# A change to a kernel

A Trainium2 kernel in Tile. Each change is traced through the code before it is run; then its result is given, and at the end why.

## The kernel

This version passes the check below. Lines that stand in the diff are not repeated here, as marked.

~~~python
from contextlib import ExitStack, contextmanager
import concourse.bass as bass
import concourse.tile as tile
from concourse import mybir
from concourse.masks import make_identity
from concourse._compat import with_exitstack
F32 = mybir.dt.float32
AF = mybir.ActivationFunctionType
ALU = mybir.AluOpType
PSUM = bass.MemoryType.PSUM
DRAM = bass.MemoryType.DRAM
P1, P2, P7, P3, P4, P5, P6 = range(7)
@with_exitstack
def kernel_body(
    ctx: ExitStack,
    tc: tile.TileContext,
    x: bass.AP,
    wq_t: bass.AP,
    wk_t: bass.AP,
    wv_t: bass.AP,
    wo_t: bass.AP,
    wup_t: bass.AP,
    wgate_t: bass.AP,
    wdown_t: bass.AP,
    cols: bass.AP,
    bo: bass.AP,
    wscale_dp: bass.AP,
    out: bass.AP,
):
    nc = tc.nc
    P = 128
    B, L, D = x.shape
    FF = wup_t.shape[1]
    KD = D // P
# ... lines 35 to 49 stand in the diff
    dram = ctx.enter_context(tc.tile_pool(name="dram", bufs=1, space=DRAM))
    @contextmanager
    def background(behind=150):
        at = tc.cur_priority
        tc.cur_priority = at + behind
        yield
        tc.cur_priority = at
    cols_sb = const.tile([P, cols.shape[1]], F32, tag="cols", name="cols_sb")
    offs = {}
    at = 0
    for name, n in (
        ("bq", KD), ("bk", KD), ("bv", KD), ("su_ug", KD),
        ("su_dp", NF), ("w_up", NF), ("w_gate", NF),
    ):
        offs[name] = at
        at += n
    def col(name, i, n=1):
        return cols_sb[:, offs[name] + i : offs[name] + i + n]
    bo_c = const.tile([P, KD], F32, tag="bo_c", name="bo_c")
    wsc_c = const.tile([P, KD], F32, tag="wsc_c", name="wsc_c")
    ident = const.tile([P, P], F32, tag="ident", name="ident")
    had = const.tile([P, P], F32, tag="had", name="had")
    ones = const.tile([P, 1], F32, tag="ones", name="ones")
    su_ug = const.tile([P, KD], F32, tag="su_ug", name="su_ug")
    su_dp = const.tile([P, NF], F32, tag="su_dp", name="su_dp")
    def load_x(b, t=None, parts=1):
        if t is None:
            t = xin.tile([P, NT, D], F32, tag="x", name=f"x_{b}")
        n = NT // parts
        for i in range(0, NT, n):
            nc.sync.dma_start(
                t[:, i : i + n], x[b, i * P : (i + n) * P, :].rearrange("(n p) d -> p n d", p=P)
            )
        return t
    def layernorm(b, xt, parts=1):
        n = NT // parts
        for i in range(0, NT, n):
            mv = small.tile([P, n, 2], F32, tag="mv", name=f"mv_{b}_{i}")
            for t in range(n):
                st = small.tile([P, 6], F32, tag="st", name=f"st_{b}_{i}_{t}")
                nc.vector.bn_stats(st, xt[:, i + t, :])
                nc.vector.bn_aggr(mv[:, t, :], st)
            rstd = small.tile([P, n], F32, tag="rstd", name=f"rstd_{b}_{i}")
            nc.vector.tensor_scalar(rstd, mv[:, :, 1], EPS, None, ALU.add)
            nc.scalar.activation(rstd, rstd, AF.Sqrt)
            nc.vector.reciprocal(rstd, rstd)
            for t in range(n):
                nc.vector.tensor_scalar(
                    xt[:, i + t, :], xt[:, i + t, :], mv[:, t, 0:1], rstd[:, t : t + 1],
                    ALU.subtract, ALU.mult,
                )
    def transposed(b, xt, xo):
        s = b % 2
        for t in range(NT):
# ... lines 104 to 123 stand in the diff
        eng.tensor_tensor(o[..., P4, :], o[..., P2, :], o[..., P6, :], ALU.subtract)
        eng.tensor_tensor(o[..., P7, :], o[..., P3, :], o[..., P7, :], ALU.subtract)
    def encode_weights(eng, w):
        eng.tensor_tensor(w[:, :, P5, :], w[:, :, P7, :], w[:, :, P4, :], ALU.add)
        eng.tensor_tensor(w[:, :, P6, :], w[:, :, P5, :], w[:, :, P1, :], ALU.subtract)
        eng.tensor_tensor(w[:, :, P3, :], w[:, :, P2, :], w[:, :, P6, :], ALU.subtract)
        eng.tensor_tensor(w[:, :, P7, :], w[:, :, P1, :], w[:, :, P7, :], ALU.subtract)
    kept = {}
    def new_w(name):
        return wpool.tile([P, 2, 7, P], F32, tag="w", name=f"w_{name}")
    def keep_w(name, w):
        d = dram.tile([P, 2 * 7 * P], F32, tag=f"d_{name}", name=f"d_{name}")
        nc.sync.dma_start(d, w.rearrange("p j s e -> p (j s e)"))
        kept[name] = d
        return w
    def stream_w(name):
# ... lines 140 to 176 stand in the diff
                nc.scalar.copy(s, p)
            else:
# ... lines 179 to 339 stand in the diff
        s = src.rearrange("p (a t h) e -> p a t (h e)", t=2, h=h)
        d = dst.rearrange("p (a t h) e -> p a t (h e)", t=2, h=h)
# ... lines 342 to 349 stand in the diff
                r[:, :, a * P : (a + 1) * P], src[:, c0 : c0 + P].rearrange("(c p) e -> p c e", p=P)
            )
        butterfly(nc.vector, r2, r, 2)
        butterfly(nc.vector, r, r2, 1)
        w = new_w(f"{name}_{f}")
        for b in range(2):
            p = ps.tile([P, 2, 2, P], F32, tag="t", name=f"pw_{name}_{f}_{b}")
            tc.keep_in_program_order(
                nc.tensor.matmul(
                    p.rearrange("p j a e -> p (j a e)"), had,
                    r[:, 2 * b : 2 * b + 2].rearrange("p c e -> p (c e)"), start=True, stop=True,
                )
            )
            for j in range(2):
                place = (slice(P1, P7 + 1, 2), slice(P2, P4 + 1, 3))[b]
                nc.scalar.activation(
                    w[:, j, place, :], p[:, j], AF.Copy, scale=su_ug[:, 2 * b + j : 2 * b + j + 1]
                )
# ... lines 368 to 376 stand in the diff
        butterfly(nc.vector, r2, r, 2)
        butterfly(nc.vector, r, r2, 1)
        return r
    def fold_down(o, r):
        for a in range(NF // 4):
            p = ps.tile([P, 4, P], F32, tag="t", name=f"pwd_{o}_{a}")
            tc.keep_in_program_order(
                nc.tensor.matmul(
                    p.rearrange("p c e -> p (c e)"), had,
                    r[:, 4 * a : 4 * a + 4].rearrange("p c e -> p (c e)"), start=True, stop=True,
                )
            )
            for c in range(4):
                nc.scalar.activation(
                    r[:, 4 * a + c], p[:, c], AF.Copy, scale=su_dp[:, 4 * a + c : 4 * a + c + 1]
                )
        nc.sync.dma_start(wd_f[:, o * P : (o + 1) * P].rearrange("(c p) e -> p c e", p=P), r)
    sources = {"q": wq_t, "k": wk_t, "v": wv_t, "o": wo_t}
    def first_w(m, g):
        if m == "gate":
            return folded_w(m, wgate_t, g)
# ... lines 398 to 417 stand in the diff
            p, m, g = queue.pop(0)
            ahead.append(((m, g), (first_w if p == 0 else later_w)(m, g)))
    def get_w(m, g):
        ask(3 if m == "down" or len(queue) < later else 2)
        key, w = ahead.pop(0)
# ... lines 423 to 429 stand in the diff
    nc.scalar.dma_start(wsc_c, wscale_dp.rearrange("(c p) -> p c", p=P))
    make_identity(nc, ident)
    had2 = const.tile([P, P], F32, tag="had2", name="had2")
    src = ident
    for i in range(7):
        dst = had if i % 2 == 0 else had2
        s = src.rearrange("p (a t h) -> p a t h", t=2, h=1 << i)
        d = dst.rearrange("p (a t h) -> p a t h", t=2, h=1 << i)
# ... lines 438 to 444 stand in the diff
    nc.vector.memset(ones, 1.0)
# ... lines 446 to 485 stand in the diff
    import concourse.bacc as bacc
    from concourse.bass_utils import run_bass_kernel_spmd
    a = {k[3:]: np.asarray(v) for k, v in inputs.items()}
    def columns(v):
        return v.reshape(-1, 128).T
    laid = {
        "x": a["attn_x"],
        "wq_t": a["attn_Wq"].T,
        "wk_t": a["attn_Wk"].T,
        "wv_t": a["attn_Wv"].T,
        "wo_t": a["attn_Wo"].T,
        "wup_t": a["ffn_W_up"].T,
        "wgate_t": a["ffn_W_gate"].T,
        "wdown_t": a["ffn_W_down"].T,
        "cols": np.concatenate(
            [
                columns(a[n])
                for n in (
                    "attn_bq", "attn_bk", "attn_bv", "ffn_SU_ug", "ffn_SU_dp", "ffn_Wscale_ug",
                )
            ],
            axis=1,
        ),
        "bo": a["attn_bo"],
        "wscale_dp": a["ffn_Wscale_dp"],
    }
    nc = bacc.Bacc("TRN2", target_bir_lowering=False, num_devices=1)
    arrays, args = {}, []
    for name, v in laid.items():
        v = np.ascontiguousarray(v)
        arrays[f"in_{name}_dram"] = v
        args.append(
            nc.dram_tensor(f"in_{name}_dram", v.shape, mybir.dt.from_np(v.dtype), kind="ExternalInput").ap()
        )
    args.append(nc.dram_tensor("out_0_dram", _OUT, F32, kind="ExternalOutput").ap())
    with tile.TileContext(nc) as tc:
        kernel_body(tc, *args)
    r = run_bass_kernel_spmd(nc, [arrays], core_ids=[0])
    return r.results[0]["out_0_dram"]
~~~

## The check

Each version is built for the chip and then run in the instruction-level simulator with its race detector on. The run must end, and the outputs must be finite and agree with the reference within bounds. A version can fail by a data race, a semaphore race, a deadlock, NaN or inf, wrong values, a read of memory that it has not written, or a refusal by the build. The simulator fills memory that was never written with NaN and refuses most reads of bytes that still belong to an earlier tile. Tile gives a tile its slot at its first write; tiles of one tag take their slots in the order in which the code first writes them, while other ready work may be reordered; a deadlock over slots is found when the kernel is built.

## Change 1, to the kernel above

~~~diff
--- before.py
+++ after.py
@@ -35,15 +35,16 @@
     NT = L // P
     NF = FF // P
     NG = NF // 2
+    NU = NG // 2
+    H = L // 2
     EPS = 1e-5
     QSCALE = 32 ** -0.5
     const = ctx.enter_context(tc.tile_pool(name="const", bufs=1))
     xop = ctx.enter_context(tc.tile_pool(name="xop", bufs=1))
-    hop = ctx.enter_context(tc.tile_pool(name="hop", bufs=4))
+    hop = ctx.enter_context(tc.tile_pool(name="hop", bufs=2))
     wpool = ctx.enter_context(tc.tile_pool(name="wpool", bufs=4))
     xin = ctx.enter_context(tc.tile_pool(name="xin", bufs=1))
-    keep = ctx.enter_context(tc.tile_pool(name="keep", bufs=1))
-    t4 = ctx.enter_context(tc.tile_pool(name="t4", bufs=8))
+    t8 = ctx.enter_context(tc.tile_pool(name="t8", bufs=6))
     snap = ctx.enter_context(tc.tile_pool(name="snap", bufs=6))
     small = ctx.enter_context(tc.tile_pool(name="small", bufs=2))
     ps = ctx.enter_context(tc.tile_pool(name="ps", bufs=2, space=PSUM))
@@ -104,20 +105,25 @@
             pt = ps.tile([P, KD, P], F32, tag="t", name=f"pt_{b}_{t}")
             for c in range(KD):
                 nc.tensor.transpose(pt[:, c, :], xt[:, t, c * P : (c + 1) * P], ident)
-            o = xo[:, :, :, t * P : (t + 1) * P]
+            q = 2 * (t // 2)
+            o = xo[:, :, q : q + 2, t % 2 * P : t % 2 * P + P]
             if s == 0:
-                nc.scalar.copy(
-                    o[:, :, P1 : P2 + 1].rearrange("p j h t -> p h j t"),
-                    pt.rearrange("p (h j) t -> p h j t", h=2),
-                )
+                nc.scalar.copy(o[:, P1 : P2 + 1], pt.rearrange("p (h j) t -> p h j t", h=2))
             else:
                 b12, b22 = pt[:, 0:2], pt[:, 2:4]
-                nc.scalar.copy(o[:, :, P3], b22)
-                nc.vector.tensor_tensor(o[:, :, P5], b12, o[:, :, P1], ALU.subtract)
-                nc.vector.tensor_tensor(o[:, :, P6], b22, o[:, :, P5], ALU.subtract)
-                nc.vector.tensor_tensor(o[:, :, P7], o[:, :, P3], b12, ALU.subtract)
+                nc.scalar.copy(o[:, P3], b22)
+                nc.vector.tensor_tensor(o[:, P5], b12, o[:, P1], ALU.subtract)
+                nc.vector.tensor_tensor(o[:, P6], b22, o[:, P5], ALU.subtract)
+                nc.vector.tensor_tensor(o[:, P7], o[:, P3], b12, ALU.subtract)
         if s == 1:
-            nc.vector.tensor_tensor(xo[:, :, P4], xo[:, :, P2], xo[:, :, P6], ALU.subtract)
+            o = xo[:, :, 0:4]
+            nc.vector.tensor_tensor(o[:, P4], o[:, P2], o[:, P6], ALU.subtract)
+    def inner_tokens(xo):
+        nc.vector.tensor_tensor(xo[:, :, P5], xo[:, :, P7], xo[:, :, P1], ALU.subtract)
+        nc.vector.tensor_tensor(xo[:, :, P6], xo[:, :, P3], xo[:, :, P5], ALU.subtract)
+        nc.vector.tensor_tensor(xo[:, :, P4], xo[:, :, P2], xo[:, :, P6], ALU.subtract)
+    def inner_t3(xo, i):
+        nc.vector.tensor_tensor(xo[:, i, P7], xo[:, i, P3], xo[:, i, P7], ALU.subtract)
     def encode_tokens(eng, o):
         eng.tensor_tensor(o[..., P5, :], o[..., P7, :], o[..., P1, :], ALU.subtract)
         eng.tensor_tensor(o[..., P6, :], o[..., P3, :], o[..., P5, :], ALU.subtract)
@@ -140,37 +146,54 @@
         w = new_w(name)
         nc.sync.dma_start(w.rearrange("p j s e -> p (j s e)"), kept[name])
         return w
-    def raw_w(name, src, r0, dr, c0, dc, eng):
+    def raw_w(name, src, n0, dn, step, c0, dc, eng):
         w = new_w(name)
         for a in range(2):
+            tiles = src[:, c0 + a * dc : c0 + a * dc + P].rearrange("(n p) e -> p n e", p=P)
             for b in range(2):
+                n = n0 + b * dn
                 place = (P1, P2, P7, P4)[2 * a + b]
-                nc.sync.dma_start(
-                    w[:, :, place, :],
-                    src[r0 + b * dr : r0 + b * dr + 2 * P, c0 + a * dc : c0 + a * dc + P].rearrange(
-                        "(j p) e -> p j e", p=P
-                    ),
-                )
+                nc.sync.dma_start(w[:, :, place, :], tiles[:, n : n + step + 1 : step])
         encode_weights(eng, w)
         return keep_w(name, w)
-    tail = []
-    def step():
-        if tail:
-            tail.pop(0)()
-    def flush():
-        while tail:
-            step()
-    def group(name, ws, os, dst, then, bias=(None, None), late=False, at_x=None, add=False, done=None):
+    def inner_w(u, i):
+        w = xin.tile([P, 2, 7, P], F32, tag="x", name=f"w2_{u}_{i}")
+        for lane, m in enumerate(("gate", "up")):
+            for a in range(2):
+                d = kept[f"{m}_{u + a * NU}"][:, :].rearrange("p (j s e) -> p j s e", j=2, s=7)
+                place = (slice(P1, P2 + 1), slice(P7, P4 + 1, 2))[a]
+                nc.sync.dma_start(w[:, lane, place, :], d[:, :, i, :])
+        encode_weights(nc.vector, w)
+        keep_w(f"gu_{u}_{i}", w)
+    agenda = []
+    now = [0, 0]
+    def at(place, fn):
+        agenda.append((now[0] + place, now[1], fn))
+        now[1] += 1
+    def advance(n):
+        now[0] += n
+        while agenda and min(agenda)[0] < now[0]:
+            step = min(agenda, key=lambda e: e[:2])
+            agenda.remove(step)
+            step[2]()
+    def drain():
+        advance(max([0] + [e[0] + 1 - now[0] for e in agenda]))
+    def bank(tag, name, n):
+        return ps.tile([P, n, L // n], F32, tag=tag, bufs={"px": 3, "py": 1, "pz": 2}[tag], name=f"{tag}_{name}")
+    def group(name, ws, rhs, dst, then, bias=(None, None), early=None, at_x=None, add=False, done=None):
         n = len(ws)
+        u = n / 2
         def product(p, i, first, ks=None):
             for k in ks or range(n):
+                r = rhs(k, i)
                 nc.tensor.matmul(
-                    p, ws[k][:, i, :], os[k][:, i, :],
+                    p.rearrange("p a t -> p (a t)") if len(r.shape) == 2 else p, ws[k][:, i, :], r,
                     start=(first and k == 0), stop=(k == n - 1), skip_group_check=True,
                 )
-        def snapshot(p, what, i):
+        def snapshot(what, i):
             s = snap.tile([P, L], F32, tag="s", name=f"{what}_{name}")
             b = bias[min(i, 1)]
+            p = px.rearrange("p a t -> p (a t)")
             if add:
                 nc.vector.tensor_tensor(s, p, dst[i], ALU.add)
             elif b is None:
@@ -179,161 +202,278 @@
                 nc.scalar.activation(s, p, AF.Identity, bias=b)
             return s
         def output(i, s, p):
-            nc.vector.tensor_tensor(dst[i], s, p, ALU.add)
+            nc.vector.tensor_tensor(dst[i], s, p.rearrange("p a t -> p (a t)"), ALU.add)
             if done:
                 done(i)
-        px = ps.tile([P, L], F32, tag="px", name=f"px_{name}")
-        py = ps.tile([P, L], F32, tag="py", name=f"py_{name}")
-        pz = ps.tile([P, L], F32, tag="pz", name=f"pz_{name}")
-        if late:
-            product(px, P1, True, range(n - 1))
-            step()
-            product(py, P2, True, range(n - 1))
-            flush()
-            product(px, P1, True, range(n - 1, n))
-            product(py, P2, True, range(n - 1, n))
-        else:
-            product(px, P1, True)
+        px, py, pz = (bank(t, name, 2) for t in ("px", "py", "pz"))
+        sums = {}
+        def p1(ks=None):
+            product(px, P1, True, ks)
+            if ks is None or n - 1 in ks:
+                sums["a"] = snapshot("sa", 0)
+        def p2():
             product(py, P2, True)
-            step()
-        sa = snapshot(px, "sa", 0)
-        output(0, sa, py)
-        product(px, P6, False)
-        flush()
-        sb = snapshot(px, "sb", 1)
-        product(pz, P7, True)
-        product(px, P5, False)
-        sc = snapshot(px, "sc", 2)
-        output(2, sc, pz)
-        def last_x():
+            output(0, sums["a"], py)
+        def p6():
+            product(px, P6, False)
+            sums["b"] = snapshot("sb", 1)
+        def p7(ks=None):
+            product(pz, P7, True, ks)
+        def p5():
+            product(px, P5, False)
+            sums["c"] = snapshot("sc", 2)
+            output(2, sums["c"], pz)
+        def p3():
             product(px, P3, False)
             if at_x:
-                at_x(px)
-        def last_z():
+                at_x(px.rearrange("p a t -> p (a t)"))
+        def p4():
             product(pz, P4, False)
-            output(1, sb, pz)
+            output(1, sums["b"], pz)
             if then:
-                then(px)
-        tail.extend((last_x, last_z))
+                then(px.rearrange("p a t -> p (a t)"))
+        if early:
+            a, b = range(early), range(early, n)
+            at(0, lambda: p1(a))
+            at(u, lambda: p7(a))
+            at(u, lambda: p1(b))
+            at(u, lambda: p7(b))
+            at(2 * u, p6)
+            at(3 * u, p2)
+            at(4 * u, p5)
+        else:
+            at(0, p1)
+            at(u, p2)
+            at(3 * u, p6)
+            at(5 * u, p7)
+            at(6 * u, p5)
+        at(9 * u, p3)
+        at(11 * u, p4)
+        advance(7 * u)
+    def block_product(name, w, x, out, add, done):
+        px, py, pz = (bank(t, name, 2) for t in ("px", "py", "pz"))
+        sums = {}
+        def product(p, i, first):
+            for lane in range(2):
+                nc.tensor.matmul(
+                    p[:, lane], w[:, lane, i, :], x[:, i, :],
+                    start=(first and lane == 0), stop=True, skip_group_check=True,
+                )
+        def read(what, m, q):
+            s = snap.tile([P, 2, H], F32, tag="s", name=f"{what}_{name}")
+            if add is None:
+                nc.scalar.copy(s, px)
+            else:
+                nc.vector.tensor_tensor(s, px, add[:, m, :, q], ALU.add)
+            return s
+        def p1():
+            product(px, P1, True)
+            sums["a"] = read("sa", 0, 0)
+        def p2():
+            product(py, P2, True)
+            nc.vector.tensor_tensor(out[:, 0, :, 0], sums["a"], py, ALU.add)
+        def p7():
+            product(pz, P7, True)
+        def p6():
+            product(px, P6, False)
+            sums["b"] = read("sb", 1, 0)
+        def p5():
+            product(px, P5, False)
+            sums["c"] = read("sc", 1, 1)
+            nc.vector.tensor_tensor(out[:, 1, :, 1], sums["c"], pz, ALU.add)
+        def p3():
+            product(px, P3, False)
+            if add is None:
+                nc.scalar.copy(out[:, 0, :, 1], px)
+            else:
+                nc.vector.tensor_tensor(out[:, 0, :, 1], px, add[:, 0, :, 1], ALU.add)
+        def p4():
+            product(pz, P4, False)
+            nc.vector.tensor_tensor(out[:, 1, :, 0], sums["b"], pz, ALU.add)
+            if done:
+                done()
+        for place, fn in ((0, p1), (2, p2), (3, p7), (4, p6), (8, p5), (12, p3), (13, p4)):
+            at(place, fn)
+        advance(7)
+    def x_rhs(xo):
+        return lambda k, i: xo[:, i, k : k + 3 : 2, :]
     def attention(p, xo, get_w, between):
-        xs = [xo[:, 0], xo[:, 1]]
-        cos = []
+        co = hop.tile([P, 2, 7, L], F32, tag="h", name=f"co_{p}")
         n = iter(range(6))
         def project(m, g, then):
             w = get_w(m, g)
-            lo = t4.tile([P, 2, L], F32, tag="t", name=f"{m}lo_{p}_{g}")
-            hi = t4.tile([P, 2, L], F32, tag="t", name=f"{m}hi_{p}_{g}")
+            r = t8.tile([P, 2, 2, L], F32, tag="t", name=f"{m}_{p}_{g}")
             b = (col("b" + m, g), col("b" + m, g + 2))
             def whole(px):
-                nc.scalar.activation(lo[:, 1], px, AF.Identity, bias=b[0])
-                then((lo, hi))
-            group(f"{m}_{p}_{g}", [w[:, 0], w[:, 1]], xs, (lo[:, 0], hi[:, 0], hi[:, 1]), whole, b)
+                nc.scalar.activation(r[:, 0, 1], px, AF.Identity, bias=b[0])
+                then(r)
+            group(
+                f"{m}_{p}_{g}", [w[:, 0], w[:, 1]], x_rhs(xo),
+                (r[:, 0, 0], r[:, 1, 0], r[:, 1, 1]), whole, b,
+            )
             between(next(n))
-        def elu_plus_one(t, name):
-            neg = t4.tile([P, 2, L], F32, tag="t", name=f"neg_{name}")
-            nc.vector.tensor_scalar(neg, t, 0.0, None, ALU.min)
-            nc.scalar.activation(neg, neg, AF.Exp)
-            nc.vector.scalar_tensor_tensor(t, t, 0.0, neg, ALU.max, ALU.add)
+        def elu_plus_one(r, name):
+            neg = t8.tile([P, 2, 2, L], F32, tag="t", name=f"neg_{name}")
+            for h in range(2):
+                nc.vector.tensor_scalar(neg[:, h], r[:, h], 0.0, None, ALU.min)
+                nc.scalar.activation(neg[:, h], neg[:, h], AF.Exp)
+                nc.vector.scalar_tensor_tensor(r[:, h], r[:, h], 0.0, neg[:, h], ALU.max, ALU.add)
         def heads(g):
-            co = hop.tile([P, 7, L], F32, tag="h", name=f"co_{p}_{g}")
-            cos.append(co)
             phi = {}
-            def with_k(ks):
-                phi["k"] = ks
+            def with_k(k):
+                phi["k"] = k
+                elu_plus_one(k, f"k_{p}_{g}")
+            def with_v(v):
+                k = phi["k"]
                 for h in range(2):
-                    elu_plus_one(ks[h], f"k_{p}_{g}_{h}")
-            def with_v(vs):
-                ks = phi["k"]
-                for h in range(2):
-                    nc.gpsimd.tensor_tensor(vs[h], vs[h], ks[h], ALU.mult)
+                    nc.gpsimd.tensor_tensor(v[:, h], v[:, h], k[:, h], ALU.mult)
                     for s in range(2):
                         nc.vector.tensor_tensor_scan(
-                            ks[h][:, s], ones.to_broadcast([P, L]), vs[h][:, s], 0.0, ALU.mult, ALU.add
+                            k[:, h, s], ones.to_broadcast([P, L]), v[:, h, s], 0.0, ALU.mult, ALU.add
                         )
-            def with_q(qs):
-                ks = phi["k"]
+            def with_q(q):
+                k = phi["k"]
+                elu_plus_one(q, f"q_{p}_{g}")
                 for h in range(2):
-                    elu_plus_one(qs[h], f"q_{p}_{g}_{h}")
                     nc.vector.scalar_tensor_tensor(
-                        co[:, h : h + 3 : 2, :], ks[h], QSCALE, qs[h], ALU.mult, ALU.mult
+                        co[:, g, h : h + 3 : 2, :], k[:, h], QSCALE, q[:, h], ALU.mult, ALU.mult
                     )
-                encode_tokens(nc.gpsimd, co)
+                encode_tokens(nc.gpsimd, co[:, g])
             project("k", g, with_k)
             project("v", g, with_v)
             project("q", g, with_q)
         for g in range(2):
             heads(g)
-        return cos
-    def project_out(p, co, get_w, s_sb):
+        return co
+    def put_by(name, t):
+        d = dram.tile([P, 4 * L], F32, tag=f"d_{name}", name=f"d_{name}")
+        nc.sync.dma_start(d, t.rearrange("p o s t -> p (o s t)"))
+        kept[name] = d
+    def fetch(name):
+        t = t8.tile([P, 2, 2, L], F32, tag="t", name=name)
+        nc.sync.dma_start(t.rearrange("p o s t -> p (o s t)"), kept[name])
+        return t
+    def project_out(p, co, get_w):
         def out_tiles(g):
             w = get_w("o", g)
             b = (bo_c[:, g : g + 1], bo_c[:, g + 2 : g + 3])
+            r = t8.tile([P, 2, 2, L], F32, tag="t", name=f"o_{p}_{g}")
+            def whole(px):
+                nc.scalar.activation(r[:, 0, 1], px, AF.Identity, bias=b[0])
+                put_by(f"s_{p}_{g}", r)
             group(
-                f"o_{p}_{g}", [w[:, 0], w[:, 1]], co,
-                (s_sb[:, g, 0], s_sb[:, g + 2, 0], s_sb[:, g + 2, 1]),
-                lambda px: nc.scalar.activation(s_sb[:, g, 1], px, AF.Identity, bias=b[0]), b,
+                f"o_{p}_{g}", [w[:, 0], w[:, 1]], lambda k, i: co[:, k, i, :],
+                (r[:, 0, 0], r[:, 1, 0], r[:, 1, 1]), whole, b,
             )
         for g in range(2):
             out_tiles(g)
-    def hidden(p, f, xo, get_w):
-        xs = [xo[:, 0], xo[:, 1]]
+    def hidden(p, f, xo, ho, get_w):
         w = get_w("gate", f)
-        lo = t4.tile([P, 2, L], F32, tag="t", name=f"glo_{p}_{f}")
-        hi = t4.tile([P, 2, L], F32, tag="t", name=f"ghi_{p}_{f}")
+        g = t8.tile([P, 2, 2, L], F32, tag="t", name=f"g_{p}_{f}")
         def with_gate(px):
-            nc.scalar.activation(lo[:, 0], lo[:, 0], AF.Silu, scale=col("w_gate", f))
-            nc.scalar.activation(lo[:, 1], px, AF.Silu, scale=col("w_gate", f))
-            nc.scalar.activation(hi, hi, AF.Silu, scale=col("w_gate", f + NG))
-        group(f"gate_{p}_{f}", [w[:, 0], w[:, 1]], xs, (lo[:, 0], hi[:, 0], hi[:, 1]), with_gate)
+            nc.scalar.activation(g[:, 0, 0], g[:, 0, 0], AF.Silu, scale=col("w_gate", f))
+            nc.scalar.activation(g[:, 0, 1], px, AF.Silu, scale=col("w_gate", f))
+            nc.scalar.activation(g[:, 1], g[:, 1], AF.Silu, scale=col("w_gate", f + NG))
+        group(
+            f"gate_{p}_{f}", [w[:, 0], w[:, 1]], x_rhs(xo),
+            (g[:, 0, 0], g[:, 1, 0], g[:, 1, 1]), with_gate,
+        )
         w = get_w("up", f)
-        ulo = t4.tile([P, 1, L], F32, tag="u", bufs=2, name=f"ulo_{p}_{f}")
-        uhi = t4.tile([P, 2, L], F32, tag="t", name=f"uhi_{p}_{f}")
-        ho = hop.tile([P, 7, L], F32, tag="h", name=f"ho_{p}_{f}")
+        r = t8.tile([P, 2, 2, L], F32, tag="t", name=f"u_{p}_{f}")
         def with_up(px):
-            nc.gpsimd.tensor_tensor(ho[:, P1], lo[:, 0], ulo[:, 0], ALU.mult)
-            nc.vector.tensor_tensor(ho[:, P7], lo[:, 1], px, ALU.mult)
-            nc.gpsimd.tensor_tensor(ho[:, P2 : P3 + 1 : 2], hi, uhi, ALU.mult)
+            nc.gpsimd.tensor_tensor(ho[:, P1], g[:, 0, 0], r[:, 0, 0], ALU.mult)
+            nc.vector.tensor_tensor(ho[:, P7], g[:, 0, 1], px, ALU.mult)
+            nc.gpsimd.tensor_tensor(ho[:, P2 : P3 + 1 : 2], g[:, 1], r[:, 1], ALU.mult)
             encode_tokens(nc.gpsimd, ho)
-        group(f"up_{p}_{f}", [w[:, 0], w[:, 1]], xs, (ulo[:, 0], uhi[:, 0], uhi[:, 1]), with_up)
-        return ho
-    def down(p, half, hos, get_w, s_sb, d_sb):
+        group(
+            f"up_{p}_{f}", [w[:, 0], w[:, 1]], x_rhs(xo),
+            (r[:, 0, 0], r[:, 1, 0], r[:, 1, 1]), with_up,
+        )
+    def hidden_unit(p, u, xo, ho, get_w, last):
+        def new(name):
+            return t8.tile([P, 2, 2, 2, H], F32, tag="t", name=f"{name}_{p}_{u}")
+        def outer(i, out, add=None, done=None):
+            w = get_w("gu", (u, i))
+            block_product(f"gu_{p}_{u}_{i}", w, xo[:, i], out, add, done)
+        def whole(t, lane):
+            return t[:, :, lane].rearrange("p m q t -> p m (q t)")
+        def sub(eng, c, a, b):
+            eng.tensor_tensor(ho[:, :, c], ho[:, :, a], ho[:, :, b], ALU.subtract)
+        def gated(t, a, s, eng):
+            g = whole(t, 0)
+            for m in range(2):
+                nc.scalar.activation(g[:, m], g[:, m], AF.Silu, scale=col("w_gate", u + m * NU + a * NG))
+            eng.tensor_tensor(ho[:, :, (P1, P7, P2, P3)[2 * a + s]], g, whole(t, 1), ALU.mult)
+        eng = nc.vector if last else nc.gpsimd
+        ra, rv, ru1 = new("a"), new("v"), new("u1")
+        rest = {}
+        def with_u1():
+            rest["u3"] = r = new("u3")
+            for m in range(2):
+                nc.gpsimd.tensor_tensor(r[:, m], ru1[:, m], rv[:, m], ALU.add)
+        def with_r():
+            for m in range(2):
+                nc.gpsimd.tensor_tensor(rv[:, m], rv[:, m], rr[:, m], ALU.add)
+            gated(rv, 1, 1, nc.gpsimd)
+        def with_c12():
+            gated(rest["u3"], 0, 1, eng)
+            sub(eng, P5, P7, P1)
+            sub(eng, P6, P3, P5)
+            sub(eng, P7, P3, P7)
+        def with_c21():
+            gated(ru1, 1, 0, eng)
+            sub(eng, P4, P2, P6)
+        outer(P1, ra)
+        outer(P5, rv)
+        outer(P6, ru1, ra, with_u1)
+        outer(P2, ra, ra, lambda: gated(ra, 0, 0, nc.gpsimd))
+        rr = new("r")
+        outer(P7, rr, ru1, with_r)
+        while "u3" not in rest:
+            advance(1)
+        outer(P3, rest["u3"], rest["u3"], with_c12)
+        outer(P4, ru1, rr, with_c21)
+    def down(p, half, hos, get_w, ds, ss):
         def out_tiles(g):
             ws = [get_w("down", (g, 2 * half + k)) for k in range(2)]
             wl = [ws[k // 2][:, k % 2] for k in range(4)]
-            places = ((g, 0), (g + 2, 0), (g + 2, 1))
+            places = ((0, 0), (1, 0), (1, 1))
             eng = (nc.gpsimd, nc.vector)[g]
+            if half:
+                d, r = ds[g], ss[g]
+            else:
+                d = t8.tile([P, 2, 2, L], F32, tag="t", name=f"dn_{p}_{g}")
             def gated(o, s):
-                nc.scalar.activation(d_sb[:, o, s], d_sb[:, o, s], AF.Silu, scale=wsc_c[:, o : o + 1])
-                eng.tensor_tensor(s_sb[:, o, s], s_sb[:, o, s], d_sb[:, o, s], ALU.mult)
+                nc.scalar.activation(
+                    d[:, o, s], d[:, o, s], AF.Silu, scale=wsc_c[:, g + 2 * o : g + 2 * o + 1]
+                )
+                eng.tensor_tensor(r[:, o, s], r[:, o, s], d[:, o, s], ALU.mult)
             def at_x(px):
                 if half == 0:
-                    nc.scalar.copy(d_sb[:, g, 1], px)
+                    nc.scalar.copy(d[:, 0, 1], px)
                 else:
-                    nc.vector.tensor_tensor(d_sb[:, g, 1], d_sb[:, g, 1], px, ALU.add)
-                    gated(g, 1)
+                    nc.vector.tensor_tensor(d[:, 0, 1], d[:, 0, 1], px, ALU.add)
+                    gated(0, 1)
             group(
-                f"dn_{p}_{half}_{g}", wl, hos, [d_sb[:, o, s] for o, s in places], None,
-                late=(g == 0), at_x=at_x, add=(half == 1), done=(lambda i: gated(*places[i])) if half else None,
+                f"dn_{p}_{half}_{g}", wl, lambda k, i: hos[k // 2][:, k % 2, i, :],
+                [d[:, o, s] for o, s in places],
+                None if half else (lambda px: put_by(f"d_{p}_{g}", d)),
+                early=(None if g else 3 if p == 0 else 2), at_x=at_x, add=(half == 1),
+                done=(lambda i: gated(*places[i])) if half else None,
             )
         for g in range(2):
             out_tiles(g)
-    def load_y(p):
-        ys = {}
-        for s in (1, 0):
-            for h in range(NT // 2):
-                y = t4.tile([P, 2, D], F32, tag="t", name=f"y_{p}_{s}_{h}")
-                nc.sync.dma_start(
-                    y, x[2 * p + s, 2 * h * P : 2 * (h + 1) * P, :].rearrange("(n p) d -> p n d", p=P)
-                )
-                ys[s, h] = y
-        return ys
-    def finish(p, s_sb, ys):
+    def load_y(p, s):
+        y = t8.tile([P, NT, D], F32, tag="t", name=f"y_{p}_{s}")
+        nc.sync.dma_start(y, x[2 * p + s].rearrange("(n p) d -> p n d", p=P))
+        return y
+    def finish(p, ss, ys):
         for s in (1, 0):
             for t in range(NT):
-                y = ys[s, t // 2][:, t % 2]
+                y = ys[s][:, t]
                 pt = ps.tile([P, KD, P], F32, tag="t", name=f"po_{p}_{s}_{t}")
                 for o in range(KD):
-                    nc.tensor.transpose(pt[:, o, :], s_sb[:, o, s, t * P : (t + 1) * P], ident)
+                    nc.tensor.transpose(pt[:, o, :], ss[o % 2][:, o // 2, s, t * P : (t + 1) * P], ident)
                 nc.vector.tensor_tensor(y, y, pt.rearrange("p o t -> p (o t)"), ALU.add)
                 nc.sync.dma_start(out[2 * p + s, t * P : (t + 1) * P, :], y)
     def butterfly(eng, dst, src, h):
@@ -342,8 +482,8 @@
         eng.tensor_tensor(d[:, :, 0], s[:, :, 0], s[:, :, 1], ALU.add)
         eng.tensor_tensor(d[:, :, 1], s[:, :, 0], s[:, :, 1], ALU.subtract)
     def folded_w(name, src, f):
-        r = t4.tile([P, KD, 2 * P], F32, tag="t", name=f"r_{name}_{f}")
-        r2 = t4.tile([P, KD, 2 * P], F32, tag="t", name=f"r2_{name}_{f}")
+        rs = t8.tile([P, 2, KD, 2 * P], F32, tag="t", name=f"r_{name}_{f}")
+        r, r2 = rs[:, 0], rs[:, 1]
         for a in range(2):
             c0 = (a * NG + f) * P
             nc.sync.dma_start(
@@ -368,9 +508,8 @@
         encode_weights(nc.vector, w)
         return keep_w(f"{name}_{f}", w)
     wd_f = dram.tile([FF, D], F32, tag="wd_f", name="wd_f")
-    def butterflies_down(o):
-        rr = keep.tile([P, 2, NF, P], F32, tag="ds"[o % 2], name=f"rd_{o}")
-        r, r2 = rr[:, 0], rr[:, 1]
+    def butterflies_down(o, rs):
+        r, r2 = rs[:, o % 2], rs[:, 2]
         nc.sync.dma_start(r, wdown_t[:, o * P : (o + 1) * P].rearrange("(c p) e -> p c e", p=P))
         butterfly(nc.vector, r2, r, 8)
         butterfly(nc.vector, r, r2, 4)
@@ -398,20 +537,24 @@
         if m == "up":
             return folded_w(m, wup_t, g)
         if m == "down":
-            og, jp = g
-            return raw_w(f"down_{og}_{jp}", wd_f, jp * 2 * P, FF // 2, og * P, 2 * P, nc.vector)
-        return raw_w(f"{m}_{g}", sources[m], 0, 2 * P, g * P, 2 * P, nc.gpsimd)
+            og, u = g
+            return raw_w(f"down_{og}_{u}", wd_f, u, NG, NU, og * P, 2 * P, nc.vector)
+        return raw_w(f"{m}_{g}", sources[m], 0, 2, 1, g * P, 2 * P, nc.gpsimd)
     def later_w(m, g):
-        return stream_w(f"down_{g[0]}_{g[1]}" if m == "down" else f"{m}_{g}")
-    order = [(m, g) for g in range(2) for m in ("k", "v", "q")]
-    for f in range(NG):
-        order += [("gate", f), ("up", f)]
-        if f == 0:
-            order += [("o", 0), ("o", 1)]
-        if f % (NG // 2) == NG // 2 - 1:
-            order += [("down", (g, 2 * (2 * f // NG) + k)) for g in range(2) for k in range(2)]
-    queue = [(p, *key) for p in range(B // 2) for key in order]
-    later = len(queue) - len(order)
+        return stream_w(f"{m}_{g}" if m in ("q", "k", "v", "o") else f"{m}_{g[0]}_{g[1]}")
+    queue = []
+    for p in range(B // 2):
+        queue += [(p, m, g) for g in range(2) for m in ("k", "v", "q")]
+        for u in range(NU):
+            if p == 0:
+                queue += [(p, m, f) for f in (u, u + NU) for m in ("gate", "up")]
+            else:
+                queue += [(p, "gu", (u, i)) for i in (P1, P5, P6, P2, P7, P3, P4)]
+            if u == 0:
+                queue += [(p, "o", 0), (p, "o", 1)]
+            if u % 2:
+                queue += [(p, "down", (g, u - 1 + k)) for g in range(2) for k in range(2)]
+    later = len([key for key in queue if key[0]])
     ahead = []
     def ask(n):
         while queue and len(ahead) < n:
@@ -423,7 +566,8 @@
         assert key == (m, g), (key, m, g)
         return w
     xs = [
-        load_x(b, hop.tile([P, 7, D], F32, tag="h", name=f"x_{b}")[:, :NT], parts=2) for b in range(2)
+        load_x(b, hop.tile([P, 2, 7, D], F32, tag="h", name=f"x_{b}")[:, 0, :NT], parts=2)
+        for b in range(2)
     ]
     nc.scalar.dma_start(cols_sb, cols)
     nc.scalar.dma_start(bo_c, bo.rearrange("(c p) -> p c", p=P))
@@ -438,7 +582,7 @@
         nc.gpsimd.tensor_tensor(d[:, :, 0, :], s[:, :, 0, :], s[:, :, 1, :], ALU.add)
         nc.gpsimd.tensor_tensor(d[:, :, 1, :], s[:, :, 0, :], s[:, :, 1, :], ALU.subtract)
         src = dst
-    xo = xop.tile([P, 2, 7, L], F32, tag="xo", name="xo_0")
+    xo = xop.tile([P, 7, 7, H], F32, tag="xo", name="xo_0")
     for b in range(2):
         layernorm(b, xs[b], parts=2)
         transposed(b, xs[b], xo)
@@ -446,40 +590,66 @@
     nc.vector.tensor_scalar(su_ug, col("su_ug", 0, KD), D ** -0.5, None, ALU.mult)
     nc.vector.tensor_tensor(su_dp, col("su_dp", 0, NF), col("w_up", 0, NF), ALU.mult)
     nc.vector.tensor_scalar(wsc_c, wsc_c, FF ** -0.5, None, ALU.mult)
+    rs = hop.tile([P, 3, NF, P], F32, tag="h", name="rd")
     rd = {}
+    jobs = []
+    def prepare(n):
+        while jobs and n:
+            with background():
+                inner_w(*jobs.pop(0))
+            n -= 1
     def between(p, n):
         if p == 0:
             if 2 <= n:
                 fold_down(n - 2, rd[n - 2])
             if 1 <= n < 5:
                 with background():
-                    rd[n - 1] = butterflies_down(n - 1)
+                    rd[n - 1] = butterflies_down(n - 1, rs)
+        else:
+            prepare(3)
     for p in range(B // 2):
+        if p:
+            with background():
+                inner_tokens(xo)
         co = attention(p, xo, get_w, lambda n: between(p, n))
-        s_sb = keep.tile([P, KD, 2, L], F32, tag="s", name=f"s_{p}")
+        if p:
+            for i in range(7):
+                inner_t3(xo, i)
         more = p + 1 < B // 2
-        for half in range(2):
-            hos = []
-            for k in range(NG // 2):
-                hos.append(hidden(p, half * (NG // 2) + k, xo, get_w))
-                if half == 0 and k == 0:
-                    project_out(p, co, get_w, s_sb)
-                if more and half == 1 and k == 0:
-                    xs = [load_x(2 * p + 2), load_x(2 * p + 3)]
-                if more and half == 1 and k == 1:
-                    for s in range(2):
-                        layernorm(2 * p + 2 + s, xs[s])
-            if more and half == 1:
-                xo = xop.tile([P, 2, 7, L], F32, tag="xo", name=f"xo_{p + 1}")
+        hos = []
+        for u in range(NU):
+            ho = hop.tile([P, 2, 7, L], F32, tag="h", name=f"ho_{p}_{u}")
+            hos.append(ho)
+            if p == 0:
+                for m in range(2):
+                    hidden(p, u + m * NU, xo, ho[:, m], get_w)
+                    prepare(4)
+                    if u == 0 and m:
+                        project_out(p, co, get_w)
+                jobs += [(u, i) for i in (P1, P5, P6, P2, P7, P3, P4)]
+            else:
+                hidden_unit(p, u, xo, ho, get_w, u % 2 == 1)
+                if u == 0:
+                    project_out(p, co, get_w)
+            if more and u == 2:
+                xs = [load_x(2 * p + 2), load_x(2 * p + 3)]
                 for s in range(2):
-                    transposed(2 * p + 2 + s, xs[s], xo)
-            if half == 0:
-                d_sb = keep.tile([P, KD, 2, L], F32, tag="d", name=f"d_{p}")
-            else:
-                ys = load_y(p)
-            down(p, half, hos, get_w, s_sb, d_sb)
-        flush()
-        finish(p, s_sb, ys)
+                    layernorm(2 * p + 2 + s, xs[s])
+            if u == 1:
+                down(p, 0, hos, get_w, None, None)
+                hos = []
+        if more:
+            xo = xop.tile([P, 7, 7, H], F32, tag="xo", name=f"xo_{p + 1}")
+            for s in range(2):
+                transposed(2 * p + 2 + s, xs[s], xo)
+        ds, ss = [], []
+        for g in range(2):
+            ds.append(fetch(f"d_{p}_{g}"))
+            ss.append(fetch(f"s_{p}_{g}"))
+        ys = {s: load_y(p, s) for s in (1, 0)}
+        down(p, 1, hos, get_w, ds, ss)
+        drain()
+        finish(p, ss, ys)
 _OUT = (8, 512, 512)
 def kernel(**inputs):
     import numpy as np
~~~

### Trace

1. Hunks in order.
- Pools: `hop` goes from 4 to 2 slots, `t4`/`keep` give way to `t8` (6 slots); `NU`, `H` are new.
- `transposed`: `xo` becomes `[P,7,7,H]`; `inner_tokens` and `inner_t3` fill further components.
- `raw_w` gets a stepped source; `inner_w` builds "gu" weights in the `xin` slot from DRAM copies.
- `tail/step/flush` become `agenda/at/advance/drain`; PSUM tags become px 3, py 1, pz 2.
- `group` is scheduled by places; `late` becomes `early`; `block_product` is new.
- Attention, output projection, `hidden`, `hidden_unit`, `down`, `load_y`, `finish` use `t8` tiles; s and d results pass through DRAM.
- `folded_w`, `butterflies_down`, the weight queue and the main loop follow.

2. Sizes. L = D = 512, so KD = NT = 4. Butterflies over h = 8 and 4 point to NF = 16, hence NG = 8, NU = 4, H = 256. PSUM: tag t takes 2 banks, plus 3 + 1 + 2, which is 8 banks; each tile is 2048 B. Exactly full and legal.

3. SBUF per partition: xo 7·7·256·4 = 50176; hop 2·28672 = 57344 (`rs` is 24576, smaller); wpool 4·7168 = 28672; xin 8192; t8 6·8192 = 49152; snap 6·2048 = 12288. Sum 205824. Const: cols 256, three matrices 1536, small columns about 192, total 1984; small about 192. Total 208000 B. The Trainium skill's SBUF page gives about 208 KiB usable, 212992 B. It fits with about 4,800 B over.

4. Names. `at` is first an integer in the `offs` loop and later a function; `background` has its own local `at`, and the loop is finished before the rebinding. `min(agenda)` compares place, then the unique counter, so it never compares functions. Nothing breaks.

5. Operand shapes. `xo[:, i, k : k + 3 : 2, :]` is [P,2,256]; `len(r.shape)` is 3, so `p` stays [P,2,256]. `co[:, k, i, :]` is [P,512], and `p` is flattened. In `transposed`, token tile t goes to blocks q, q+1 with q = 0 or 2, offset 0 or 128; `x_rhs` with k = 0 reads blocks 0 and 2, the two token halves of feature lane 0. Consistent.

6. Does a normal n = 2 group overlap its successor safely? u = 1; places are P1 0, P2 1, P6 3, P7 5, P5 6, P3 9, P4 11; advance 7. The successor starts at 7: P1 7, P2 8, old P3 9, P6 10, old P4 11, P7 12, P5 13. At most two px are live, and pz changes at 12. Three px and two pz suffice. Block products have P7 at 3 and P4 at 13, with the next P7 at 10: two pz live, also enough.

7. Slots of `t8` in `hidden_unit`: ra, rv, ru1, u3, rr make five; the next unit's ra is the sixth, and the following rv needs the old ra, whose last use is in the P2 callback, long emitted. Before `down(p, 1, ...)`, six tiles are fetched (2 d, 2 s, 2 y); the pending callback only touches tiles already held. No cycle appears. For `wpool`, new loads can wait on old weights, but the old weights' last matmuls need no newer weight.

8. The `hop` order for p = 0 begins: x_0, x_1, `rs`, `co_0`, `ho_0_0`, `ho_0_1`. `ho_0_0` waits for `rs`, last used by `fold_down` at n = 5; `ho_0_1` waits for `co_0`, last used by `project_out`. Both are emitted before those first writes. No deadlock is seen.

9. Now `down`, where `hos[k // 2][:, k % 2, i, :]` is read. For p = 0, k = 3 is `ho_0_1[:, 1]`, i.e. `hidden(0, 5, ...)`. It is written only in `with_up`, called from `p4` by `then(...)`. When is that emitted relative to the `down` matmuls?
The last "up" group starts at time T with n = 2, so `at(9 * u, p3)` is T+9 and `at(11 * u, p4)` is T+11. `advance(7 * u)` leaves now = T+7. `prepare(4)` does not advance.
`down` g = 0 has n = 4, u = 2, `early` = 3, a = 0..2, b = 3. Its entries: `at(0, ... p1(a))` at T+7; `at(u, ... p7(a))`, `at(u, ... p1(b))`, `at(u, ... p7(b))` all at T+9; `at(2 * u, p6)` at T+11; P2 T+13; P5 T+15. `advance(14)` runs them by (place, counter).
Order: P1 over k 0..2; up P3 (T+9, older counter); P7 over k 0..2; P1 over k = 3; P7 over k = 3; only then up P4 (T+11) with `with_up`; then P6.

10. So the matmuls for k = 3 read `ho_0_1[:, 1, P1]` and `ho_0_1[:, 1, P7]` ahead of `nc.gpsimd.tensor_tensor(ho[:, P1], ...)`, `nc.vector.tensor_tensor(ho[:, P7], ...)` and `encode_tokens`. Could dependency tracking rescue this? It orders accesses as traced: a read traced first becomes a read that the later write must follow. Nothing else writes that half; `hidden(0, 1, ...)` writes only `ho[:, 0]`.

11. Is p > 0 the same? There `early` = 2. The last block product begins 7 before `down`, so its P4 is at relative 6. `ho` P1 comes from the P2 callback; P7, P5 and P6 from `with_c12`, emitted at relative -1. P1b and P7b at 2 are covered; P2 at 6 follows `with_c21` by counter. That path is sound, so the fault is confined to p = 0, in both halves.

12. What do the read bytes hold? The slot of `ho_0_1` is reused: earlier tiles such as x_1 or `co_0` occupied it. The [.,1,P1] bytes in the new tile are unwritten and still belong to an earlier tile, which the simulator refuses to read. Stale finite values would otherwise give wrong numbers, but the refusal comes first.

13. Weighing. Space, banks and slot order close. The certain fault is the k = 3 contribution at `at(u, lambda: p1(b))`, two places before `with_up` at p = 0, on every schedule. The expected first failure is a read of bytes that the tile has not written.

Verdict before the run: it reads memory that it has not written, or goes out of bounds (chance of passing: 4 in 100).

### Result

The version read memory that it had not written, or went out of bounds.

~~~text
RuntimeError: Attempt to read data for sbuf tensor ho_0_1_976 (id: 107) accessed memory that's potentially conflicting with
  - co_0_240 (line 301, id: 35)
~~~

## Trying a fix

Step 9 found it: `ho_0_1` still covers `co_0` bytes when `p1(b)` and `p7(b)` read its lane 1 at T+9, before `with_up` at T+11. Same slip: `inner_t3` overwrites block P7 of components P3 and P4 before the last query group's pending `p3` and `p4` read it.

~~~diff
--- before.py
+++ after.py
@@ -237,6 +237,6 @@
             at(0, lambda: p1(a))
             at(u, lambda: p7(a))
-            at(u, lambda: p1(b))
-            at(u, lambda: p7(b))
+            at(2 * u, lambda: p1(b))
+            at(2 * u, lambda: p7(b))
             at(2 * u, p6)
             at(3 * u, p2)
@@ -615,5 +615,5 @@
         if p:
             for i in range(7):
-                inner_t3(xo, i)
+                at(5 if i in (P3, P4) else 0, lambda xo=xo, i=i: inner_t3(xo, i))
         more = p + 1 < B // 2
         hos = []
~~~

At T+11 the older counter puts `with_up` first, then `p1(b)`, `p7(b)` and `p6`. The live PSUM banks stay at two px and two pz. `inner_t3` for P3 and P4 runs one place after the query tail, far ahead of their block products; the others run before the first product. No storage is added. The remaining risk is another wrong value in code the first failure kept from running. Chance of passing: 83 in 100.

The patched version passed the check.

The passing run confirms that the deferred reads now follow their writes in the check; the patched version was not run on a chip. The patch cures the reported fault. It also moves the b-part matmuls to `2 * u` for p > 0, where `u` already sufficed; no other agenda entry lies between the two places there, so the emitted order stays the same. The tie with `with_up` holds only for these group sizes. No run tested the `inner_t3` hunk alone.

## Why change 1 failed

Tile orders accesses as the code traces them, so a write emitted after a read cannot feed it. The rule that decides is the agenda order in the code. Before the change, `flush()` in the `late` branch ran every pending tail before the last k was multiplied. A chip would be harmed: the matmuls would multiply leftover bytes, by the code; not run.

The same rule covers the deferred readers of `xo`: an in-place update traced ahead of them changes what they read. Before the change, no step rewrote a block of `xo` that pending matmuls still had to read.

The trace in hindsight. Step 9 decided it, with step 10; the message confirms step 12's reused slot.

Step 11 holds for the reads of `ho` in `down`: its places recount correctly. Step 1 is false where it says that `inner_t3` fills further components: it rewrites block P7 in place. The trace never followed that up, and so missed a second fault: for p > 0 `inner_t3(xo, i)` runs over all seven i right after attention, while the last "q" group's P3 and P4 are pending 2 and 4 places ahead. Both read `xo[:, i, k : k + 3 : 2, :]`, which for k = 0 includes block 2, already overwritten. By the code those products would be wrong; no run showed it, since the read error stopped first and the patched version mended both.

Step 2's NF = 16 is inferred; its defining shape is not printed. Steps 6 and 7 found no slot deadlock, and the program did reach simulation.

To carry over. When work is deferred by place numbers scaled to group size, compare each early read's place with the previous group's remaining places, at every change of size; also check direct in-place updates against deferred readers of the same tile.
